# Reordered early-phase schedule on TensorE, ScalarE and VectorE, with the opening loads split over two queues

A Trainium2 kernel in raw Bass, reviewed for correctness before it was run.

## The reference

~~~python
import numpy as np
import jax
import jax.numpy as jnp
def _softmax(x, axis=-1):
    return jax.nn.softmax(x, axis=axis)
def _gelu(x):
    return jax.nn.gelu(x, approximate=True)
def _silu(x):
    return jax.nn.silu(x)
def _sigmoid(x):
    return jax.nn.sigmoid(x)
def _layernorm(x, axis=-1, eps=1e-05):
    m = jnp.mean(x, axis=axis, keepdims=True)
    v = jnp.var(x, axis=axis, keepdims=True)
    return (x - m) / jnp.sqrt(v + eps)
def _scatter_add(tgt, idx, src, axis=0):
    return tgt.at[idx].add(src)
def _segment_sum(src, seg, n):
    return jax.ops.segment_sum(src, seg, n)
kernel_name = 'mk_cond_resid_d1_seqx_r2_7f8ea8'
def setup_inputs(seed: int=0):
    np.random.seed(seed)
    _w = jnp.asarray
    def _rec_inputs():
        import jax
        import jax.numpy as jnp
        _rk = jax.random.key(seed)
        x = -5.722e-05 + 0.9998 * jax.random.normal(jax.random.fold_in(_rk, 1), (2, 2048, 512), jnp.float32)
        _lenS = 2048 - jax.random.randint(jax.random.fold_in(_rk, 7), (2,), 0, max(1, 2048 // 4) + 1, jnp.int32)
        _lenS2 = 2048 - jax.random.randint(jax.random.fold_in(_rk, 8), (2,), 0, max(1, 2048 // 4) + 1, jnp.int32)
        cond_1024 = -0.0142567 + 1.00875 * jax.random.normal(jax.random.fold_in(_rk, 11), (2, 512), jnp.float32)
        return (x, cond_1024)
    x, cond_1024 = _rec_inputs()
    def _L0_cond_setup():
        import jax, jax.numpy as jnp
        import numpy as np
        MODEL_DIM = 512
        NUM_HEADS = 16
        HEAD_DIM = MODEL_DIM // NUM_HEADS
        BATCH = 16
        KEY_LEN = 2048
        key = jax.random.key(seed)
        ks = jax.random.split(key, 10)
        u = lambda k, shape: jax.random.uniform(k, shape, jnp.float32, -0.5, 0.5)
        return {'hidden_states': jax.random.normal(ks[0], (BATCH, 1, MODEL_DIM), jnp.float32), 'key_value_states': jax.random.normal(ks[1], (BATCH, KEY_LEN, MODEL_DIM), jnp.float32), 'Wq': u(ks[2], (MODEL_DIM, MODEL_DIM)), 'bq': u(ks[3], (MODEL_DIM,)), 'Wk': u(ks[4], (MODEL_DIM, MODEL_DIM)), 'bk': u(ks[5], (MODEL_DIM,)), 'Wv': u(ks[6], (MODEL_DIM, MODEL_DIM)), 'bv': u(ks[7], (MODEL_DIM,)), 'Wo': u(ks[8], (MODEL_DIM, MODEL_DIM)), 'bo': u(ks[9], (MODEL_DIM,))}
    _L0_cond_all = _L0_cond_setup()
    _L0_cond_in = {k: v for k, v in _L0_cond_all.items() if k in ('Wq', 'bq', 'Wk', 'bk', 'Wv', 'bv', 'Wo', 'bo')}
    del _L0_cond_all
    return {'x': x, 'cond_1024': cond_1024, 'L0_cond_Wq': _L0_cond_in['Wq'], 'L0_cond_bq': _L0_cond_in['bq'], 'L0_cond_Wk': _L0_cond_in['Wk'], 'L0_cond_bk': _L0_cond_in['bk'], 'L0_cond_Wv': _L0_cond_in['Wv'], 'L0_cond_bv': _L0_cond_in['bv'], 'L0_cond_Wo': _L0_cond_in['Wo'], 'L0_cond_bo': _L0_cond_in['bo']}
def reference(x, cond_1024, L0_cond_Wq, L0_cond_bq, L0_cond_Wk, L0_cond_bk, L0_cond_Wv, L0_cond_bv, L0_cond_Wo, L0_cond_bo):
    import jax
    import jax.numpy as jnp
    def _L0_cond_ref(hidden_states, key_value_states, Wq, bq, Wk, bk, Wv, bv, Wo, bo):
        import jax, jax.numpy as jnp
        import numpy as np
        MODEL_DIM = 512
        NUM_HEADS = 16
        HEAD_DIM = MODEL_DIM // NUM_HEADS
        BATCH = 16
        KEY_LEN = 2048
        B, K = (key_value_states.shape[0], key_value_states.shape[1])
        H, Dh = (NUM_HEADS, HEAD_DIM)
        q = hidden_states @ Wq.T + bq
        k = key_value_states @ Wk.T + bk
        v = key_value_states @ Wv.T + bv
        q = q.reshape(B, 1, H, Dh).transpose(0, 2, 1, 3)
        k = k.reshape(B, K, H, Dh).transpose(0, 2, 1, 3)
        v = v.reshape(B, K, H, Dh).transpose(0, 2, 1, 3)
        q = q / jnp.sqrt(jnp.asarray(Dh, q.dtype))
        scores = jnp.einsum('bhqd,bhkd->bhqk', q, k)[:, :, 0, :]
        attn = jnp.clip(scores, 0.0, 1.0)
        context = attn[..., None] * v
        context = context.transpose(0, 2, 1, 3).reshape(B, K, H * Dh)
        output = context @ Wo.T + bo
        return output
    x = x + _L0_cond_ref(cond_1024[:, None, :], x, L0_cond_Wq, L0_cond_bq, L0_cond_Wk, L0_cond_bk, L0_cond_Wv, L0_cond_bv, L0_cond_Wo, L0_cond_bo)
    return x
_drawn_inputs = setup_inputs
def setup_inputs(seed=0):
    import zlib
    import numpy as np
    out = dict(_drawn_inputs(seed))
    spreads = {}
    factors = {'L0_cond_bo': 5.945}
    for name, (base, spread) in spreads.items():
        noise = np.random.default_rng([zlib.crc32(name.encode()), seed]).standard_normal(out[name].shape)
        drawn = base * np.exp(spread * noise) if base else spread * noise
        out[name] = jnp.asarray(drawn.astype(out[name].dtype))
    for name, factor in factors.items():
        out[name] = (out[name] * factor).astype(out[name].dtype)
    return out
~~~

## The kernel before

This version passed the check below.

Parts that the change does not touch are left out, as marked.

~~~python
from contextlib import ExitStack
import numpy as np
import concourse.bass as bass
from concourse import mybir
P = 128
BATCH = 2
LEN = 2048
D = 512
HEADS = 16
HEAD_DIM = D // HEADS
KT = D // P
MT = D // P
NT = D // P
ROWS = 512
REP = P // HEADS
SUPERS = 4
HALF = 2 * ROWS
WBLOCK = 2 * 256
WARM_UP = 11
SCALE = float(HEAD_DIM) ** -0.5
ROW_HI, ROW_LO, ROW_SMALL = 0, HEADS, 2 * HEADS
C_SELECT = 0
C_SAME = C_SELECT + P
C_HEAD = C_SAME + P
C_LO = C_HEAD + HEADS
C_FOLD = C_LO + 1
C_PAIR = C_FOLD + BATCH * HEADS
C_ALL = C_PAIR + BATCH
F32 = mybir.dt.float32
F32R = mybir.dt.float32r
ALU = mybir.AluOpType
ACT = mybir.ActivationFunctionType
# ... lines 33 to 35 left out
FIRST_PHASE_KINDS = (B11, B21, T3, B22)
VALUES, OUTPUTS = "values", "outputs"
PHASES = ((VALUES, 0), (VALUES, 1), (OUTPUTS, 0), (VALUES, 2), (OUTPUTS, 1), (VALUES, 3), (OUTPUTS, 2), (OUTPUTS, 3))
LAST = len(PHASES) - 1
VALUES_AT = [PHASES.index((VALUES, s)) for s in range(SUPERS)]
OUTPUTS_AT = [PHASES.index((OUTPUTS, s)) for s in range(SUPERS)]
def made(kind, phase):
    return phase + (kind in FIRST_PHASE_KINDS)
def build(nc, x_t, wv_t, wo_t, wq_t, wk_t, cond_t, columns, constants, out_t):
    with ExitStack() as ctx:
        def sb(name, shape, dtype=F32):
            return ctx.enter_context(nc.sbuf_tensor(name, shape, dtype))
        def sem(name):
            return ctx.enter_context(nc.semaphore(name))
# ... lines 50 to 78 left out
        wo_raw, wo_sums = work[2][:, 0:2, :], work[2][:, 2:4, :]
        def wblock(raw, n):
            return raw.rearrange("p t (b n) -> p (t b) n", n=WBLOCK)[:, n, :]
        def wq_raw(k):
# ... lines 83 to 87 left out
        banks = [ctx.enter_context(nc.psum_tensor(name, [P, 2, ROWS], F32)) for name in ("bank_x", "bank_y", "bank_z")]
        score_bank = [ctx.enter_context(nc.psum_tensor(f"score_bank{h}", [P, ROWS], F32)) for h in range(2)]
# ... lines 90 to 95 left out
        def side(phase):
            return banks[1 - phase % 2]
        last_bank = banks[2]
        wv_loaded = [sem(f"wv_loaded{n}") for n in range(4)]
        wo_loaded = sem("wo_loaded")
        small_loaded = sem("small_loaded")
        wq_loaded = [sem(f"wq_loaded{k}") for k in range(KT)]
        wk_loaded = [sem(f"wk_loaded{m}") for m in range(MT)]
        x_loaded = [sem(f"x_loaded{q}") for q in range(4)]
        x_first = [sem(f"x_first{k}") for k in range(2)]
        first_half_hi, first_half_lo = sem("first_half_hi"), sem("first_half_lo")
        x_t1_ready, x_t2_ready = sem("x_t1_ready"), sem("x_t2_ready")
        x_t3_ready, x_t4_ready = sem("x_t3_ready"), sem("x_t4_ready")
        residual_added = [sem(f"residual_added{q}") for q in range(4)]
        stored = [sem(f"stored{q}") for q in range(4)]
        warm_ready = sem("warm_ready")
        wv_sum_ready, wo_sum_ready = sem("wv_sum_ready"), sem("wo_sum_ready")
        wv_hi_ready, wv_lo_ready = sem("wv_hi_ready"), sem("wv_lo_ready")
        wo_hi_ready, wo_lo_ready = sem("wo_hi_ready"), sem("wo_lo_ready")
# ... lines 115 to 147 left out
        def raw(kind, phase):
            what, s = PHASES[phase]
            place = {B11: Q11, T3: Q12, B21: Q21, B22: Q22}
            if what == VALUES:
                return x_raw[:, place[kind], :] if kind in place else x_sum[:, :]
            return context_set(s)[:, place.get(kind, Q11), :]
        def flat(of, kind):
            return of[:, kind, :, :].rearrange("p t n -> p (t n)")
        def pair(of, q):
            return of[:, q, :].rearrange("p (t n) -> p t n", t=2)
        def score_number(s, half):
            return 2 * s + half
        def loads(q, s):
            return 16 * (s + (q != Q11))
        block = ctx.enter_context(nc.Block())
        @block.sync
        def _(sp):
            def load_x(s, q):
                sp.dma_start(x_raw[:, q, :], x_t[s, q]).then_inc(x_loaded[q], 16)
            def load_wv(n):
                sp.dma_start(wblock(wv_raw, n), wv_t[:, n, :]).then_inc(wv_loaded[n], 16)
            def reload_x(s, kind, q):
                before = VALUES_AT[s - 1]
                sp.wait_ge(hi_ready[kind], made(kind, before))
                sp.wait_ge(lo_ready[kind], made(kind, before))
                load_x(s, q)
            def next_x(s):
                if s > 1:
                    sp.wait_ge(lo_ready[T4], made(T4, VALUES_AT[s - 1]))
                reload_x(s, B11, Q11)
                reload_x(s, T3, Q12)
                reload_x(s, B22, Q22)
                reload_x(s, B21, Q21)
            def store(s, q):
                sp.wait_ge(residual_added[q], 16 * (s + 1))
                sp.dma_start(out_t[s, q], output_set(s)[:, q, :]).then_inc(stored[q], 16)
            load_wv(0)
            for k in range(2):
                at = slice(k * ROWS, (k + 1) * ROWS)
                sp.dma_start(x_raw[:, Q11, at], x_t[0, Q11, :, at]).then_inc(x_first[k], 16)
            load_wv(1)
            load_x(0, Q21)
            for to, of in ((cond[:, :, :], cond_t), (cols[:, :, :], columns), (const[:, :], constants)):
                sp.dma_start(to, of).then_inc(small_loaded, 16)
            load_wv(2)
            load_wv(3)
            load_x(0, Q12)
            load_x(0, Q22)
            for k in range(KT):
                sp.dma_start(wq_raw(k), wq_t[:, k, :]).then_inc(wq_loaded[k], 16)
            for m in range(MT):
                sp.dma_start(wk_raw(m), wk_t[:, m, :]).then_inc(wk_loaded[m], 16)
            sp.dma_start(wo_raw.rearrange("p t n -> p (t n)"), wo_t.rearrange("p b n -> p (b n)")).then_inc(wo_loaded, 16)
            next_x(1)
            next_x(2)
# ... lines 203 to 208 left out
            store(1, Q22)
            sp.wait_ge(hi_ready[T3], made(T3, VALUES_AT[3]))
            sp.wait_ge(lo_ready[T3], made(T3, VALUES_AT[3]))
            sp.dma_start(x_raw[:, Q12, :], x_t[3, Q12]).then_inc(x_loaded[Q12], 16)
            store(1, Q21)
            store(1, Q12)
# ... lines 215 to 218 left out
            for q, ready, count in ((Q11, out11_added, LAST), (Q22, out22_added, LAST)):
                sp.wait_ge(ready, count)
                sp.dma_start(out_t[3, q], output_set(3)[:, q, :]).then_inc(stored[q], 16)
            for j in range(2):
                sp.wait_ge(out21_ready, j + 1)
                sp.dma_start(out_t[3, Q21, :, j * ROWS:(j + 1) * ROWS],
                             output_set(3)[:, Q21, j * ROWS:(j + 1) * ROWS]).then_inc(stored[Q21], 16)
            for j in range(2):
                sp.wait_ge(out12_added, LAST + j)
                sp.dma_start(out_t[3, Q12, :, j * ROWS:(j + 1) * ROWS],
                             output_set(3)[:, Q12, j * ROWS:(j + 1) * ROWS]).then_inc(stored[Q12], 16)
            for q, count in ((Q11, SUPERS), (Q22, SUPERS), (Q21, SUPERS + 1), (Q12, SUPERS + 1)):
                sp.wait_ge(stored[q], 16 * count)
        @block.tensor
        def _(pe):
# ... lines 234 to 259 left out
            def product_b11(phase):
                if phase == 1:
                    pe.wait_ge(first_out, 4)
                wait(pe, out11_added, phase - 1)
                product(phase, B11, W11, grown(phase))
            def product_b21(phase):
                if phase == 1:
                    pe.wait_ge(first_out, 8)
                wait(pe, out21_copied, 2 * (phase - 1))
                product(phase, B21, W12, side(phase))
            def product_t2(phase):
                pe.wait_ge(b11_copied, 2 * phase)
                product(phase, T2, S2, grown(phase), grows=True)
            def product_t1(phase):
                if phase == 1:
                    pe.wait_ge(first_out, 6)
                wait(pe, out12_added, phase - 1)
                product(phase, T1, S1, last_bank)
            def product_t3(phase):
                pe.wait_ge(u2_copied, 2 * phase)
                product(phase, T3, S3, grown(phase), grows=True)
# ... lines 281 to 283 left out
            def product_b22(phase):
                pe.wait_ge(out22_added, phase)
                product(phase, B22, S4, last_bank, grows=True)
            def scores(s, half):
                bank, b = score_bank[half][:, :], s // 2
                wait(pe, relu_ready, score_number(s, half) - 1)
# ... lines 290 to 300 left out
                return mm
            def spread(s, half):
                pe.wait_ge(score_parts_ready, score_number(s, half) + 1)
                pe.matmul(score_bank[half][:, :], select[:, :], score_parts[:, :], start=True, stop=True).then_inc(spread_done, 1)
            def first_product(bank, form, count, kind, first, last, semaphore):
                for w, y in ((wv_hi, form_hi), (wv_hi, form_lo), (wv_lo, form_hi)):
# ... lines 307 to 310 left out
                    for k in range(2):
                        if w is wv_hi and count == 1 and kind == B11 and k == 0:
                            pe.wait_ge(first_half_hi if y is form_hi else first_half_lo, 1)
                        elif w is wv_hi:
                            pe.wait_ge(hi_ready[kind] if y is form_hi else lo_ready[kind], 1)
                        for j in range(2):
                            mm = pe.matmul(bank[:, j, :], w[:, form, k, j * P:(j + 1) * P], y[:, kind, k, :],
                                           start=first and w is wv_hi and y is form_hi and k == 0,
                                           stop=last and w is wv_lo and k == 1)
                            if semaphore is not None and w is wv_lo and k == 1:
                                mm.then_inc(semaphore, 1)
            def rows(out, vectors, hi_semaphore, lo_semaphore):
# ... lines 323 to 328 left out
                return mm
            pe.wait_ge(warm_ready, 1)
            for _ in range(WARM_UP):
                pe.matmul(last_bank[:, 0, :], warm[:, 0:P], warm[:, 0:ROWS], start=True, stop=True)
# ... lines 333 to 346 left out
            rows(a_rows_psum, q_parts, wk_hi_ready, wk_lo_ready).then_inc(a_rows_done, 1)
            pe.wait_ge(first_out, 2)
            first_product(banks[0], S3, 3, T3, True, False, None)
            pe.wait_ge(a_rows_ready, 1)
# ... lines 351 to 358 left out
            pe.wait_ge(c_ready, 1)
            scores(0, 0).then_inc(score_done, 1)
            product_t1(1)
            scores(0, 1).then_inc(score_done, 1)
            pe.wait_ge(select_ready, 1)
            spread(0, 0)
            for phase in range(1, LAST + 1):
                what, s = PHASES[phase]
                before, s_before = PHASES[phase - 1]
                product_b11(phase)
                if phase == 1:
                    spread(0, 1)
                else:
                    product_t4(phase - 1)
                    product_b22(phase - 1)
                    if before == VALUES:
                        scores(s_before, 1).then_inc(score_done, 1)
                product_b21(phase)
                if what == VALUES:
                    if s == 2:
                        pe.wait_ge(a_ready, 6)
                    scores(s, 0).then_inc(score_done, 1)
                if before == VALUES and phase > 1:
                    spread(s_before, 1)
                product_t2(phase)
                if what == VALUES:
                    spread(s, 0)
                if phase > 1:
                    product_t1(phase)
                product_t3(phase)
            product_t4(LAST)
            product_b22(LAST)
        @block.scalar
        def _(act):
            def hi(kind, phase):
                what, s = PHASES[phase]
                if what == VALUES:
                    semaphore, count = {
                        B11: (x_loaded[Q11], loads(Q11, s)), B21: (x_loaded[Q21], loads(Q21, s)),
                        B22: (x_loaded[Q22], loads(Q22, s)),
                        T1: (x_t1_ready, s), T2: (x_t2_ready, s), T3: (x_t3_ready, s), T4: (x_t4_ready, s)}[kind]
                    act.wait_ge(semaphore, count)
                else:
                    semaphore = {B11: context_ready[Q11], B21: context_ready[Q21], B22: context_ready[Q22],
                                 T1: c_t1_ready, T2: c_t2_ready, T3: c_t3_ready, T4: c_t4_ready}[kind]
                    act.wait_ge(semaphore, s + 1)
                before, s_before = PHASES[phase - 1]
                if phase == 1 and kind in (T1, T2):
                    act.wait_ge(a_rows_done, 1)
                elif before == VALUES and kind in FIRST_PHASE_KINDS:
                    act.wait_ge(score_done, score_number(s_before, kind in (T3, B22)) + 1)
                else:
                    wait(act, done[kind], 2 * (phase - 1))
                nc.scalar.copy(flat(form_hi, kind), raw(kind, phase)).then_inc(hi_ready[kind], 1)
            def home_free(phase, q):
                what, s = PHASES[phase]
                if what == VALUES and s == 1:
                    act.wait_ge(wv_lo_ready, 8)
                elif (what == VALUES and s > 1) or (what == OUTPUTS and s == 3):
                    old = OUTPUTS_AT[s - 2] if what == VALUES else OUTPUTS_AT[2]
                    for kind in {Q11: (T4,), Q12: (T3,), Q21: (B21, T4), Q22: (B22, T2, T3)}[q]:
                        act.wait_ge(lo_ready[kind], made(kind, old))
                elif s == 0:
                    act.wait_ge(wo_lo_ready, 7)
                else:
                    act.wait_ge(stored[q], 16 * s)
            def copy_out(phase, q, of, scale, semaphore, done_semaphore, done_count):
                what, s = PHASES[phase]
                bias = bv if what == VALUES else bo
                home_free(phase, q)
                for j in range(2):
                    act.wait_ge(done_semaphore, done_count + j + 1)
                    tile = 2 * (q in (Q21, Q22)) + j
                    nc.scalar.activation(result_set(phase)[:, q, j * ROWS:(j + 1) * ROWS], of[:, j, :], ACT.Identity,
                                         bias=bias[:, tile:tile + 1], scale=scale).then_inc(semaphore, 1)
            def copy_b11(phase):
                copy_out(phase, Q11, grown(phase), 1.0, b11_copied, done[B11], 2 * (phase - 1))
            def copy_u2(phase):
                copy_out(phase, Q12, grown(phase), -1.0, u2_copied, done[T2], 2 * (phase - 1))
            def copy_u3(phase):
                copy_out(phase, Q22, grown(phase), -1.0, u3_copied, done[T3], 2 * (phase - 1))
            def copy_out21(phase):
                copy_out(phase, Q21, grown(phase), 1.0, out21_copied, done[T4], 2 * (phase - 1))
            def round_scores(s, half):
                act.wait_ge(score_done, score_number(s, half) + 1)
                wait(act, score_parts_ready, score_number(s, half))
                nc.scalar.copy(score_hi[:, :], score_bank[half][:, :]).then_inc(score_hi_ready, 1)
            def relu_scores(s, half):
                act.wait_ge(spread_done, score_number(s, half) + 1)
                if s > 0:
                    for q in ((Q11, Q21), (Q12, Q22))[half]:
                        act.wait_ge(context_ready[q], s)
                b = s // 2
                nc.scalar.activation(relu[:, half, :], score_bank[half][:, :], ACT.Relu,
                                     bias=c_score[:, b:b + 1]).then_inc(relu_ready, 1)
            def first_hi(kind, q):
                act.wait_ge(x_loaded[q], 16)
                nc.scalar.copy(flat(form_hi, kind), x_raw[:, q, :]).then_inc(hi_ready[kind], 1)
            def wv_part(form, n):
                act.wait_ge(wv_loaded[n], 16)
                nc.scalar.copy(flat(wv_hi, form), wblock(wv_raw, n)).then_inc(wv_hi_ready, 1)
            def wv_sum_part(form, n):
                act.wait_ge(wv_sum_ready, n + 1)
                nc.scalar.copy(flat(wv_hi, form), wblock(wv_sums, n)).then_inc(wv_hi_ready, 1)
            def first_values(q, bank, count):
                for j in range(2):
                    act.wait_ge(first_done, count + j + 1)
                    tile = 2 * (q in (Q21, Q22)) + j
                    nc.scalar.activation(context_set(0)[:, q, j * ROWS:(j + 1) * ROWS], bank[:, j, :], ACT.Identity,
                                         bias=bv[:, tile:tile + 1], scale=1.0).then_inc(first_out, 1)
            def first_half(k):
                act.wait_ge(x_first[k], 16)
                return nc.scalar.copy(form_hi[:, B11, k, :], x_raw[:, Q11, k * ROWS:(k + 1) * ROWS])
            def wo_part(form, n):
                act.wait_ge(wo_loaded, 16)
                nc.scalar.copy(flat(wo_hi, form), wblock(wo_raw, n)).then_inc(wo_hi_ready, 1)
            def wo_sum_part(form, n):
                act.wait_ge(wo_sum_ready, n + 1)
                nc.scalar.copy(flat(wo_hi, form), wblock(wo_sums, n)).then_inc(wo_hi_ready, 1)
            first_half(0).then_inc(first_half_hi, 1)
            wv_part(W11, 0)
            first_half(1).then_inc(hi_ready[B11], 1)
            wv_part(W12, 1)
            first_hi(B21, Q21)
            wv_part(S3, 2)
            wv_part(W22, 3)
            first_hi(T3, Q12)
            first_hi(B22, Q22)
            act.wait_ge(small_loaded, 48)
            first_values(Q11, banks[0], 0)
            for k in range(KT):
                act.wait_ge(wq_loaded[k], 16)
                nc.scalar.copy(qk_tile(form_hi, k), wq_raw(k)).then_inc(wq_hi_ready, 1)
            wv_sum_part(S1, 0)
            wv_sum_part(S2, 1)
            wv_sum_part(S4, 2)
            first_values(Q21, banks[1], 2)
            act.wait_ge(q_rows_done, 1)
            nc.scalar.copy(q_rows, q_rows_psum[:, :]).then_inc(q_rows_ready, 1)
            for m in range(MT):
                act.wait_ge(wk_loaded[m], 16)
                nc.scalar.copy(qk_tile(form_hi, m), wk_raw(m)).then_inc(wk_hi_ready, 1)
            wo_part(W11, 0)
            wo_part(W12, 1)
            act.wait_ge(wq_lo_ready, KT)
            first_values(Q12, banks[2], 4)
            act.wait_ge(a_rows_done, 1)
            nc.scalar.copy(a_rows, a_rows_psum[:, :]).then_inc(a_rows_ready, 1)
            hi(T1, 1)
            wo_sum_part(S1, 0)
            wo_sum_part(S2, 1)
            first_values(Q22, banks[0], 6)
            wv_sum_part(S3, 3)
            round_scores(0, 0)
            hi(B11, 1)
            hi(B21, 1)
            hi(T2, 1)
            hi(T3, 1)
            hi(B22, 1)
            round_scores(0, 1)
            relu_scores(0, 0)
            copy_b11(1)
            relu_scores(0, 1)
            hi(T4, 1)
            round_scores(1, 0)
            hi(B11, 2)
            hi(B21, 2)
            copy_u2(1)
            relu_scores(1, 0)
            wo_sum_part(S3, 2)
            wo_part(W22, 3)
            wo_sum_part(S4, 3)
            copy_u3(1)
            hi(T1, 2)
            hi(T2, 2)
            for phase in range(2, LAST + 1):
                what, s = PHASES[phase]
                before, s_before = PHASES[phase - 1]
                copy_b11(phase)
                copy_out21(phase - 1)
                if phase == 2:
                    round_scores(1, 1)
                hi(T4, phase)
                if before == VALUES and phase > 2:
                    round_scores(s_before, 1)
                hi(B22, phase)
                hi(T3, phase)
                if before == VALUES:
                    relu_scores(s_before, 1)
                if what == VALUES:
                    round_scores(s, 0)
                if phase < LAST:
                    hi(B11, phase + 1)
                    hi(B21, phase + 1)
# ... lines 553 to 561 left out
        def _(pool):
            def add_residual(s, q, semaphore, count):
                pool.wait_ge(semaphore, count)
                pool.dma_start(output_set(s)[:, q, :], x_t[s, q], accum_op=ALU.add).then_inc(residual_added[q], 16)
            nc.gpsimd.memset(score_parts[:, :].bitcast(F32), 0.0).then_inc(zeros_ready, 1)
            nc.gpsimd.memset(score_hi[:, :].bitcast(F32), 0.0).then_inc(zeros_ready, 1)
# ... lines 568 to 578 left out
        def _(dve):
            def lo_part(to, of, hi):
                return nc.vector.tensor_tensor(to, of, hi.bitcast(F32), ALU.subtract)
            def lo(kind, phase):
                dve.wait_ge(hi_ready[kind], made(kind, phase))
                lo_part(flat(form_lo, kind), raw(kind, phase), flat(form_hi, kind)).then_inc(lo_ready[kind], 1)
            def split_scores(s, half):
                number = score_number(s, half)
                dve.wait_ge(score_hi_ready, number + 1)
                wait(dve, spread_done, number)
                nc.vector.scalar_tensor_tensor(
                    out=score_parts[:, :], in0=score_hi[:, :].bitcast(F32), scalar=const[:, C_LO:C_LO + 1],
                    in1=score_bank[half][:, :], op0=ALU.mult, op1=ALU.add).then_inc(score_parts_ready, 1)
            def context(s, q, semaphore, count):
                half = q in (Q12, Q22)
                dve.wait_ge(semaphore, count)
# ... lines 595 to 598 left out
            def add_out(phase, q, bank, kind, copied, semaphore):
                dve.wait_ge(done[kind], 2 * phase)
                dve.wait_ge(copied, 2 * phase)
                to = pair(result_set(phase), q)
                nc.vector.tensor_tensor(to, bank[:, :, :], to, ALU.add).then_inc(semaphore, 1)
            def add_out11(phase):
                add_out(phase, Q11, side(phase), B21, b11_copied, out11_added)
            def add_out22(phase):
                add_out(phase, Q22, last_bank, T1, u3_copied, out22_added)
            def add_out12(phase):
                add_out(phase, Q12, last_bank, B22, u2_copied, out12_added)
            def context_t1(phase):
                s = PHASES[phase][1]
                dve.wait_ge(hi_ready[B11], made(B11, phase))
                dve.wait_ge(context_ready[Q11], s + 1)
                dve.wait_ge(context_ready[Q12], s + 1)
                blocks = context_set(s)
                nc.vector.tensor_tensor(blocks[:, Q11, :], blocks[:, Q11, :], blocks[:, Q12, :], ALU.add).then_inc(c_t1_ready, 1)
            def context_t3(phase):
                s = PHASES[phase][1]
                dve.wait_ge(context_ready[Q22], s + 1)
                blocks = context_set(s)
                nc.vector.tensor_tensor(blocks[:, Q12, :], blocks[:, Q12, :], blocks[:, Q22, :], ALU.add).then_inc(c_t3_ready, 1)
            def context_t2(phase):
                s = PHASES[phase][1]
                dve.wait_ge(hi_ready[T1], made(T1, phase))
                dve.wait_ge(c_t1_ready, s + 1)
                blocks = context_set(s)
                nc.vector.tensor_tensor(blocks[:, Q11, :], blocks[:, Q11, :], blocks[:, Q22, :], ALU.add).then_inc(c_t2_ready, 1)
            def context_t4(phase):
                s = PHASES[phase][1]
                dve.wait_ge(hi_ready[T2], made(T2, phase))
                dve.wait_ge(c_t2_ready, s + 1)
                dve.wait_ge(context_ready[Q21], s + 1)
                blocks = context_set(s)
                nc.vector.tensor_tensor(blocks[:, Q11, :], blocks[:, Q11, :], blocks[:, Q21, :], ALU.add).then_inc(c_t4_ready, 1)
            def x_t1(phase):
                s = PHASES[phase][1]
                dve.wait_ge(x_loaded[Q11], loads(Q11, s))
                dve.wait_ge(x_loaded[Q12], loads(Q12, s))
                nc.vector.tensor_tensor(x_sum[:, :], x_raw[:, Q11, :], x_raw[:, Q12, :], ALU.add).then_inc(x_t1_ready, 1)
            def x_t3(phase):
                s = PHASES[phase][1]
                dve.wait_ge(x_loaded[Q22], loads(Q22, s))
                nc.vector.tensor_tensor(x_raw[:, Q12, :], x_raw[:, Q12, :], x_raw[:, Q22, :], ALU.add).then_inc(x_t3_ready, 1)
            def x_t2(phase):
                s = PHASES[phase][1]
                dve.wait_ge(hi_ready[T1], made(T1, phase))
                dve.wait_ge(x_t1_ready, s)
                nc.vector.tensor_tensor(x_sum[:, :], x_sum[:, :], x_raw[:, Q22, :], ALU.add).then_inc(x_t2_ready, 1)
            def x_t4(phase):
                s = PHASES[phase][1]
                dve.wait_ge(hi_ready[T2], made(T2, phase))
                dve.wait_ge(x_t2_ready, s)
                dve.wait_ge(x_loaded[Q21], loads(Q21, s))
                nc.vector.tensor_tensor(x_sum[:, :], x_sum[:, :], x_raw[:, Q21, :], ALU.add).then_inc(x_t4_ready, 1)
            def add_x(q, copied):
                dve.wait_ge(copied, 2 * LAST)
                if q == Q12:
                    dve.wait_ge(x_loaded[Q12], loads(Q12, SUPERS))
                to = output_set(3)[:, q, :]
                nc.vector.tensor_tensor(to, to, x_raw[:, q, :], ALU.add).then_inc(x_added, 1)
            def first_lo(kind, q):
                dve.wait_ge(hi_ready[kind], 1)
                lo_part(flat(form_lo, kind), x_raw[:, q, :], flat(form_hi, kind)).then_inc(lo_ready[kind], 1)
            def wv_part(form, n, count):
                dve.wait_ge(wv_hi_ready, count)
                lo_part(flat(wv_lo, form), wblock(wv_raw, n), flat(wv_hi, form)).then_inc(wv_lo_ready, 1)
            def wv_sum_part(form, n, count):
                dve.wait_ge(wv_hi_ready, count)
                lo_part(flat(wv_lo, form), wblock(wv_sums, n), flat(wv_hi, form)).then_inc(wv_lo_ready, 1)
            def wo_part(form, of, n, count):
                dve.wait_ge(wo_hi_ready, count)
                lo_part(flat(wo_lo, form), wblock(of, n), flat(wo_hi, form)).then_inc(wo_lo_ready, 1)
            def first_half(k):
                return lo_part(form_lo[:, B11, k, :], x_raw[:, Q11, k * ROWS:(k + 1) * ROWS], form_hi[:, B11, k, :])
            def wv_sum(n, a, b, op):
                nc.vector.tensor_tensor(wblock(wv_sums, n), a, b, op).then_inc(wv_sum_ready, 1)
            def wo_sum(n, a, b, op):
                nc.vector.tensor_tensor(wblock(wo_sums, n), a, b, op).then_inc(wo_sum_ready, 1)
            nc.vector.memset(work[0][:, 0, 0:ROWS], 0.0).then_inc(warm_ready, 1)
            dve.wait_ge(first_half_hi, 1)
            first_half(0).then_inc(first_half_lo, 1)
            wv_part(W11, 0, 1)
            dve.wait_ge(hi_ready[B11], 1)
            first_half(1).then_inc(lo_ready[B11], 1)
            wv_part(W12, 1, 2)
            first_lo(B21, Q21)
            wv_part(S3, 2, 3)
            wv_part(W22, 3, 4)
# ... lines 689 to 697 left out
            dve.wait_ge(zeros_ready, 4)
            nc.vector.tensor_copy(cond_parts[:, :, 0:BATCH], cond[:, :, :]).then_inc(cond_hi_ready, 1)
            dve.wait_ge(cond_hi_ready, 1)
            lo_part(cond_parts[:, :, BATCH:2 * BATCH], cond[:, :, :], cond_parts[:, :, 0:BATCH]).then_inc(cond_ready, 1)
# ... lines 702 to 720 left out
            dve.wait_ge(q_ready, 1)
            nc.vector.tensor_copy(q_parts[:, :, 0:BATCH * HEADS], q_heads[:, :, :]).then_inc(q_hi_ready, 1)
            dve.wait_ge(q_hi_ready, 1)
            lo_part(q_parts[:, :, BATCH * HEADS:2 * BATCH * HEADS], q_heads[:, :, :],
# ... lines 725 to 739 left out
            dve.wait_ge(a_done, 1)
            nc.vector.tensor_copy(a_full[:, 0:KT, :], a_psum).then_inc(a_full_ready, 1)
            dve.wait_ge(a_full_ready, 1)
            nc.vector.tensor_tensor(a_full[:, KT:KT + 2, :], a_full[:, 2:4, :], a_full[:, 0:2, :], ALU.subtract).then_inc(a_full_ready, 1)
            dve.wait_ge(a_full_ready, 2)
            for b in range(BATCH):
# ... lines 746 to 756 left out
            x_t3(1)
            x_t2(1)
            wo_part(S1, wo_sums, 0, 3)
            wo_part(S2, wo_sums, 1, 4)
            wv_sum_part(S3, 3, 8)
            split_scores(0, 0)
            lo(B11, 1)
            lo(B21, 1)
            lo(T2, 1)
            lo(T3, 1)
            lo(B22, 1)
            split_scores(0, 1)
            context(0, Q11, first_out, 2)
            x_t4(1)
            context(0, Q21, first_out, 4)
            add_out11(1)
            lo(T4, 1)
            split_scores(1, 0)
            lo(B11, 2)
            lo(B21, 2)
            context(0, Q12, first_out, 6)
            context(0, Q22, first_out, 8)
            add_out22(1)
            context_t1(2)
            wo_part(S3, wo_sums, 2, 5)
            lo(T1, 2)
            context(1, Q11, out11_added, 1)
            context_t3(2)
            context_t2(2)
            wo_part(W22, wo_raw, 3, 6)
            wo_part(S4, wo_sums, 3, 7)
            lo(T2, 2)
            for phase in range(2, LAST + 1):
                what, s = PHASES[phase]
                before, s_before = PHASES[phase - 1]
                if phase == 2:
                    split_scores(1, 1)
                if what == OUTPUTS:
                    context_t4(phase)
                else:
                    x_t4(phase)
                lo(T4, phase)
                if before == VALUES:
                    context(s_before, Q21, out21_copied, 2 * (phase - 1))
                add_out12(phase - 1)
                if before == VALUES and phase > 2:
                    split_scores(s_before, 1)
                lo(B22, phase)
                lo(T3, phase)
                if phase == LAST:
                    add_x(Q11, b11_copied)
                    dve.wait_ge(x_added, 1)
                add_out11(phase)
                if what == VALUES:
                    split_scores(s, 0)
                if phase < LAST:
# ... lines 813 to 817 left out
                if phase < LAST and PHASES[phase + 1][0] == OUTPUTS:
                    context_t1(phase + 1)
                elif phase < LAST:
                    x_t1(phase + 1)
                if phase < LAST:
                    lo(T1, phase + 1)
                if what == VALUES:
                    context(s, Q11, out11_added, phase)
                if phase < LAST and PHASES[phase + 1][0] == OUTPUTS:
                    context_t3(phase + 1)
                    context_t2(phase + 1)
                elif phase < LAST:
                    x_t3(phase + 1)
                    x_t2(phase + 1)
                if phase == LAST:
                    add_x(Q12, u2_copied)
                    add_x(Q22, u3_copied)
                    dve.wait_ge(x_added, 3)
                add_out22(phase)
                if phase < LAST:
                    lo(T2, phase + 1)
            for j in range(2):
                dve.wait_ge(done[T4], 2 * LAST - 1 + j)
                at = slice(j * ROWS, (j + 1) * ROWS)
                nc.vector.scalar_tensor_tensor(
                    out=output_set(3)[:, Q21, at], in0=grown(LAST)[:, j, :], scalar=bo[:, 2 + j:3 + j],
                    in1=x_raw[:, Q21, at], op0=ALU.add, op1=ALU.add).then_inc(out21_ready, 1)
            for j in range(2):
                dve.wait_ge(done[B22], 2 * LAST - 1 + j)
                to = output_set(3)[:, Q12, j * ROWS:(j + 1) * ROWS]
                nc.vector.tensor_tensor(to, last_bank[:, j, :], to, ALU.add).then_inc(out12_added, 1)
def constant_columns():
    const = np.zeros((P, C_ALL), np.float32)
# ... lines 851 to 867 left out
def kernel(x, cond_1024, L0_cond_Wq, L0_cond_bq, L0_cond_Wk, L0_cond_bk, L0_cond_Wv, L0_cond_bv, L0_cond_Wo,
# ... lines 869 to 889 left out
    ins = [nc.dram_tensor(name, a.shape, mybir.dt.from_np(a.dtype), kind="ExternalInput").ap()
           for name, a in laid.items()]
    out = nc.dram_tensor("out_t", (SUPERS, 4, P, HALF), F32, kind="ExternalOutput").ap()
# ... lines 893 to 897 left out
~~~

## The change

The change shortens the start of the kernel and closes gaps in phases 1 to 3. The first two `Wv` blocks are loaded from the ScalarE queue while SyncE brings in the first quarter of `x` as one transfer, so `x_first` disappears and `loads(s)` becomes uniform. Phases 1 and 2 are written out by hand on ScalarE and VectorE so that splits, score rounding, copies out of PSUM and context products are issued closer to when TensorE needs them. TensorE's phase 1 order and the place of `add_out22` in the later loop are adjusted to match.

~~~diff
--- before.py
+++ after.py
@@ -15,9 +15,9 @@
 REP = P // HEADS
 SUPERS = 4
 HALF = 2 * ROWS
 WBLOCK = 2 * 256
-WARM_UP = 11
+WARM_UP = 10
 SCALE = float(HEAD_DIM) ** -0.5
 ROW_HI, ROW_LO, ROW_SMALL = 0, HEADS, 2 * HEADS
 C_SELECT = 0
 C_SAME = C_SELECT + P
@@ -101,9 +101,8 @@
         small_loaded = sem("small_loaded")
         wq_loaded = [sem(f"wq_loaded{k}") for k in range(KT)]
         wk_loaded = [sem(f"wk_loaded{m}") for m in range(MT)]
         x_loaded = [sem(f"x_loaded{q}") for q in range(4)]
-        x_first = [sem(f"x_first{k}") for k in range(2)]
         first_half_hi, first_half_lo = sem("first_half_hi"), sem("first_half_lo")
         x_t1_ready, x_t2_ready = sem("x_t1_ready"), sem("x_t2_ready")
         x_t3_ready, x_t4_ready = sem("x_t3_ready"), sem("x_t4_ready")
         residual_added = [sem(f"residual_added{q}") for q in range(4)]
@@ -156,10 +155,10 @@
         def pair(of, q):
             return of[:, q, :].rearrange("p (t n) -> p t n", t=2)
         def score_number(s, half):
             return 2 * s + half
-        def loads(q, s):
-            return 16 * (s + (q != Q11))
+        def loads(s):
+            return 16 * (s + 1)
         block = ctx.enter_context(nc.Block())
         @block.sync
         def _(sp):
             def load_x(s, q):
@@ -180,13 +179,9 @@
                 reload_x(s, B21, Q21)
             def store(s, q):
                 sp.wait_ge(residual_added[q], 16 * (s + 1))
                 sp.dma_start(out_t[s, q], output_set(s)[:, q, :]).then_inc(stored[q], 16)
-            load_wv(0)
-            for k in range(2):
-                at = slice(k * ROWS, (k + 1) * ROWS)
-                sp.dma_start(x_raw[:, Q11, at], x_t[0, Q11, :, at]).then_inc(x_first[k], 16)
-            load_wv(1)
+            load_x(0, Q11)
             load_x(0, Q21)
             for to, of in ((cond[:, :, :], cond_t), (cols[:, :, :], columns), (const[:, :], constants)):
                 sp.dma_start(to, of).then_inc(small_loaded, 16)
             load_wv(2)
@@ -373,30 +368,34 @@
                     product_b22(phase - 1)
                     if before == VALUES:
                         scores(s_before, 1).then_inc(score_done, 1)
                 product_b21(phase)
-                if what == VALUES:
+                if what == VALUES and phase > 1:
                     if s == 2:
                         pe.wait_ge(a_ready, 6)
                     scores(s, 0).then_inc(score_done, 1)
                 if before == VALUES and phase > 1:
                     spread(s_before, 1)
                 product_t2(phase)
-                if what == VALUES:
-                    spread(s, 0)
-                if phase > 1:
+                if phase == 1:
+                    scores(1, 0).then_inc(score_done, 1)
+                    product_t3(1)
+                    spread(1, 0)
+                else:
+                    if what == VALUES:
+                        spread(s, 0)
                     product_t1(phase)
-                product_t3(phase)
+                    product_t3(phase)
             product_t4(LAST)
             product_b22(LAST)
         @block.scalar
         def _(act):
             def hi(kind, phase):
                 what, s = PHASES[phase]
                 if what == VALUES:
                     semaphore, count = {
-                        B11: (x_loaded[Q11], loads(Q11, s)), B21: (x_loaded[Q21], loads(Q21, s)),
-                        B22: (x_loaded[Q22], loads(Q22, s)),
+                        B11: (x_loaded[Q11], loads(s)), B21: (x_loaded[Q21], loads(s)),
+                        B22: (x_loaded[Q22], loads(s)),
                         T1: (x_t1_ready, s), T2: (x_t2_ready, s), T3: (x_t3_ready, s), T4: (x_t4_ready, s)}[kind]
                     act.wait_ge(semaphore, count)
                 else:
                     semaphore = {B11: context_ready[Q11], B21: context_ready[Q21], B22: context_ready[Q22],
@@ -466,16 +465,18 @@
                     tile = 2 * (q in (Q21, Q22)) + j
                     nc.scalar.activation(context_set(0)[:, q, j * ROWS:(j + 1) * ROWS], bank[:, j, :], ACT.Identity,
                                          bias=bv[:, tile:tile + 1], scale=1.0).then_inc(first_out, 1)
             def first_half(k):
-                act.wait_ge(x_first[k], 16)
+                act.wait_ge(x_loaded[Q11], 16)
                 return nc.scalar.copy(form_hi[:, B11, k, :], x_raw[:, Q11, k * ROWS:(k + 1) * ROWS])
             def wo_part(form, n):
                 act.wait_ge(wo_loaded, 16)
                 nc.scalar.copy(flat(wo_hi, form), wblock(wo_raw, n)).then_inc(wo_hi_ready, 1)
             def wo_sum_part(form, n):
                 act.wait_ge(wo_sum_ready, n + 1)
                 nc.scalar.copy(flat(wo_hi, form), wblock(wo_sums, n)).then_inc(wo_hi_ready, 1)
+            for n in range(2):
+                act.dma_start(wblock(wv_raw, n), wv_t[:, n, :]).then_inc(wv_loaded[n], 16)
             first_half(0).then_inc(first_half_hi, 1)
             wv_part(W11, 0)
             first_half(1).then_inc(hi_ready[B11], 1)
             wv_part(W12, 1)
@@ -512,35 +513,46 @@
             round_scores(0, 0)
             hi(B11, 1)
             hi(B21, 1)
             hi(T2, 1)
+            round_scores(0, 1)
+            relu_scores(0, 0)
             hi(T3, 1)
             hi(B22, 1)
-            round_scores(0, 1)
-            relu_scores(0, 0)
             copy_b11(1)
             relu_scores(0, 1)
-            hi(T4, 1)
-            round_scores(1, 0)
             hi(B11, 2)
             hi(B21, 2)
             copy_u2(1)
-            relu_scores(1, 0)
+            round_scores(1, 0)
+            hi(T4, 1)
             wo_sum_part(S3, 2)
             wo_part(W22, 3)
             wo_sum_part(S4, 3)
             copy_u3(1)
+            relu_scores(1, 0)
             hi(T1, 2)
+            copy_b11(2)
+            copy_out21(1)
             hi(T2, 2)
-            for phase in range(2, LAST + 1):
+            round_scores(1, 1)
+            hi(T3, 2)
+            relu_scores(1, 1)
+            hi(T4, 2)
+            hi(B22, 2)
+            hi(B11, 3)
+            hi(B21, 3)
+            copy_u2(2)
+            copy_u3(2)
+            hi(T1, 3)
+            hi(T2, 3)
+            for phase in range(3, LAST + 1):
                 what, s = PHASES[phase]
                 before, s_before = PHASES[phase - 1]
                 copy_b11(phase)
                 copy_out21(phase - 1)
-                if phase == 2:
-                    round_scores(1, 1)
                 hi(T4, phase)
-                if before == VALUES and phase > 2:
+                if before == VALUES:
                     round_scores(s_before, 1)
                 hi(B22, phase)
                 hi(T3, phase)
                 if before == VALUES:
@@ -633,14 +645,14 @@
                 blocks = context_set(s)
                 nc.vector.tensor_tensor(blocks[:, Q11, :], blocks[:, Q11, :], blocks[:, Q21, :], ALU.add).then_inc(c_t4_ready, 1)
             def x_t1(phase):
                 s = PHASES[phase][1]
-                dve.wait_ge(x_loaded[Q11], loads(Q11, s))
-                dve.wait_ge(x_loaded[Q12], loads(Q12, s))
+                dve.wait_ge(x_loaded[Q11], loads(s))
+                dve.wait_ge(x_loaded[Q12], loads(s))
                 nc.vector.tensor_tensor(x_sum[:, :], x_raw[:, Q11, :], x_raw[:, Q12, :], ALU.add).then_inc(x_t1_ready, 1)
             def x_t3(phase):
                 s = PHASES[phase][1]
-                dve.wait_ge(x_loaded[Q22], loads(Q22, s))
+                dve.wait_ge(x_loaded[Q22], loads(s))
                 nc.vector.tensor_tensor(x_raw[:, Q12, :], x_raw[:, Q12, :], x_raw[:, Q22, :], ALU.add).then_inc(x_t3_ready, 1)
             def x_t2(phase):
                 s = PHASES[phase][1]
                 dve.wait_ge(hi_ready[T1], made(T1, phase))
@@ -649,14 +661,14 @@
             def x_t4(phase):
                 s = PHASES[phase][1]
                 dve.wait_ge(hi_ready[T2], made(T2, phase))
                 dve.wait_ge(x_t2_ready, s)
-                dve.wait_ge(x_loaded[Q21], loads(Q21, s))
+                dve.wait_ge(x_loaded[Q21], loads(s))
                 nc.vector.tensor_tensor(x_sum[:, :], x_sum[:, :], x_raw[:, Q21, :], ALU.add).then_inc(x_t4_ready, 1)
             def add_x(q, copied):
                 dve.wait_ge(copied, 2 * LAST)
                 if q == Q12:
-                    dve.wait_ge(x_loaded[Q12], loads(Q12, SUPERS))
+                    dve.wait_ge(x_loaded[Q12], loads(SUPERS))
                 to = output_set(3)[:, q, :]
                 nc.vector.tensor_tensor(to, to, x_raw[:, q, :], ALU.add).then_inc(x_added, 1)
             def first_lo(kind, q):
                 dve.wait_ge(hi_ready[kind], 1)
@@ -675,9 +687,9 @@
             def wv_sum(n, a, b, op):
                 nc.vector.tensor_tensor(wblock(wv_sums, n), a, b, op).then_inc(wv_sum_ready, 1)
             def wo_sum(n, a, b, op):
                 nc.vector.tensor_tensor(wblock(wo_sums, n), a, b, op).then_inc(wo_sum_ready, 1)
-            nc.vector.memset(work[0][:, 0, 0:ROWS], 0.0).then_inc(warm_ready, 1)
+            nc.vector.memset(work[0][:, 0, 0:ROWS], 1.0).then_inc(warm_ready, 1)
             dve.wait_ge(first_half_hi, 1)
             first_half(0).then_inc(first_half_lo, 1)
             wv_part(W11, 0, 1)
             dve.wait_ge(hi_ready[B11], 1)
@@ -762,45 +774,61 @@
             split_scores(0, 0)
             lo(B11, 1)
             lo(B21, 1)
             lo(T2, 1)
+            split_scores(0, 1)
             lo(T3, 1)
             lo(B22, 1)
-            split_scores(0, 1)
             context(0, Q11, first_out, 2)
+            context(0, Q21, first_out, 4)
             x_t4(1)
-            context(0, Q21, first_out, 4)
             add_out11(1)
-            lo(T4, 1)
-            split_scores(1, 0)
             lo(B11, 2)
             lo(B21, 2)
+            split_scores(1, 0)
             context(0, Q12, first_out, 6)
+            lo(T4, 1)
             context(0, Q22, first_out, 8)
-            add_out22(1)
             context_t1(2)
             wo_part(S3, wo_sums, 2, 5)
+            add_out22(1)
             lo(T1, 2)
             context(1, Q11, out11_added, 1)
             context_t3(2)
             context_t2(2)
+            add_out12(1)
             wo_part(W22, wo_raw, 3, 6)
+            lo(T2, 2)
+            split_scores(1, 1)
+            lo(T3, 2)
+            context_t4(2)
             wo_part(S4, wo_sums, 3, 7)
-            lo(T2, 2)
-            for phase in range(2, LAST + 1):
+            lo(T4, 2)
+            context(1, Q21, out21_copied, 2)
+            lo(B22, 2)
+            add_out11(2)
+            lo(B11, 3)
+            lo(B21, 3)
+            context(1, Q12, out12_added, 1)
+            add_out22(2)
+            context(1, Q22, out22_added, 1)
+            x_t1(3)
+            lo(T1, 3)
+            x_t3(3)
+            x_t2(3)
+            lo(T2, 3)
+            for phase in range(3, LAST + 1):
                 what, s = PHASES[phase]
                 before, s_before = PHASES[phase - 1]
-                if phase == 2:
-                    split_scores(1, 1)
                 if what == OUTPUTS:
                     context_t4(phase)
                 else:
                     x_t4(phase)
                 lo(T4, phase)
                 if before == VALUES:
                     context(s_before, Q21, out21_copied, 2 * (phase - 1))
                 add_out12(phase - 1)
-                if before == VALUES and phase > 2:
+                if before == VALUES:
                     split_scores(s_before, 1)
                 lo(B22, phase)
                 lo(T3, phase)
                 if phase == LAST:
@@ -824,17 +852,19 @@
                 if what == VALUES:
                     context(s, Q11, out11_added, phase)
                 if phase < LAST and PHASES[phase + 1][0] == OUTPUTS:
                     context_t3(phase + 1)
+                    add_out22(phase)
                     context_t2(phase + 1)
                 elif phase < LAST:
                     x_t3(phase + 1)
+                    add_out22(phase)
                     x_t2(phase + 1)
-                if phase == LAST:
+                else:
                     add_x(Q12, u2_copied)
                     add_x(Q22, u3_copied)
                     dve.wait_ge(x_added, 3)
-                add_out22(phase)
+                    add_out22(phase)
                 if phase < LAST:
                     lo(T2, phase + 1)
             for j in range(2):
                 dve.wait_ge(done[T4], 2 * LAST - 1 + j)
~~~

## The check

The check is the build for the chip, then a run in the instruction-level simulator with its race detector on. The run must end, and the outputs must be finite and agree with the reference within bounds. The ways it can end:

A. it passes
B. a data race: two accesses to the same memory (SBUF, PSUM or DRAM) that nothing orders, a PSUM bank conflict among them
C. a semaphore race: a wait that different increments can meet, or an increment or clear that is not ordered with a wait and can change what the wait sees
D. deadlock or hang: instructions wait on each other for ever, whether the build finds the cycle, the simulator stops, or the run times out
E. NaN or inf turns up in an output or on the way
F. wrong values: finite, but they differ from the reference by more than the check allows
G. a read of memory that was never written or still holds another tile's data, or an access out of bounds
H. the build refuses the kernel: no space, an operand or instruction that the hardware rules do not allow, or a check of the builder such as low-precision accumulation
I. the chip stops the program with an error

## The review, before the run

**Loads.** `load_x(0, Q11)` now adds 16 to `x_loaded[Q11]`, so `loads(s) = 16 * (s + 1)` is right for all four quarters. `add_x` still waits for 80. `first_half` waits for 16, and the reload of Q11 waits for `hi_ready[B11]` and `lo_ready[B11]`, so a later load cannot meet that wait. The `wv_raw` blocks 0 and 1 were unguarded at the start before and still are. Each has its own semaphore. Safe.

**Warm-up.** The fill changes from 0.0 to 1.0 and the count from 11 to 10. The first visible product groups begin with `start=True`, so the residue in `last_bank` is overwritten. Low risk.

**Score chain.** `score_hi` is guarded by `wait(act, score_parts_ready, number)`, `score_parts` by `wait(dve, spread_done, number)`, and the banks by `relu_ready >= number - 1`. With `scores(1, 0)` after `product_t2(1)`, `hi(B11, 2)` needs `score_done >= 3`. TensorE gets there using `b11_copied` 2 and `relu_ready` 1, both produced earlier on ScalarE. Safe.

**Shared forms and x.** `hi` keeps its waits for `done[kind]`, `score_done` or, for T1 and T2 in phase 1, `a_rows_done`, and `lo` waits for `hi_ready`. `x_sum` is rewritten by `x_t1(3)` only after its wait for `x_loaded[Q11]` 48, and SyncE issues that load only after its wait for `lo_ready[T4]` 1, which `lo(T4, 1)` raises. The in-place context sums keep their waits. No new unordered pair was found.

**The hand-written phase 2, the least trusted place.** The Trainium skill's page "PSUM — Partial Sum Buffer" says that the ScalarE and VectorE queues are strict FIFO, so an unmet wait holds everything behind it.

ScalarE now runs `hi(T1, 2)`, `copy_b11(2)`, `copy_out21(1)`, `hi(T2, 2)`. `copy_b11(2)` calls `copy_out`, which first calls `home_free(2, Q11)`. `PHASES[2]` is `(OUTPUTS, 0)`, so the branch taken is `elif s == 0: act.wait_ge(wo_lo_ready, 7)`. It protects `wo_raw` and `wo_sums`, whose memory takes the first output set.

`wo_lo_ready` rises once per VectorE `wo_part`. The `wo_hi_ready` thresholds fix the order: W11 and W12 are 1 and 2, S1 is 3, S2 is 4, S3 is 5, W22 is 6, S4 is 7. ScalarE makes exactly seven `wo` high parts, so the value 7 needs `wo_part(S4, wo_sums, 3, 7)`.

VectorE now runs `wo_part(W22, wo_raw, 3, 6)`, `lo(T2, 2)`, `split_scores(1, 1)`, `lo(T3, 2)`, `context_t4(2)`, and only then `wo_part(S4, ...)`. `lo(T2, 2)` waits for `hi_ready[T2] >= made(T2, 2)`. T2 is not in `FIRST_PHASE_KINDS`, so that is 2. `hi(T2, 1)` gives 1, and the second increment comes only from `hi(T2, 2)`, which stands behind `copy_b11(2)` on ScalarE.

The cycle is: `copy_b11(2)` needs S4's low part; that is behind `lo(T2, 2)`; that needs `hi(T2, 2)`; that is behind `copy_b11(2)`. ScalarE holds at `wo_lo_ready` 6 of 7 and VectorE at `hi_ready[T2]` 1 of 2. TensorE then stops at `product_b21(2)`, since `out21_copied` needs `copy_out21(1)`, also behind the blocked copy.

The earlier order had no cycle. ScalarE issued `hi(T2, 2)` before `copy_b11(2)`, and VectorE ran `wo_part(S4, ...)` before `lo(T2, 2)`.

**Is the point reached?** Yes. ScalarE's waits up to `hi(T1, 2)` are met: `spread_done` 3, `done[T3]` 2, `c_t1_ready` 1, `done[T1]` 2. VectorE gets past `add_out12(1)`, because TensorE finishes `product_b22(1)` using `out22_added` 1, `u3_copied` 2 and the T4 split. No other engine increments either semaphore, and no earlier race was found.

**Numerics and build.** The arithmetic, shapes and dtypes of the phase work are unchanged.

Chances: A 2, B 2, C 1, D 92, E 0.5, F 1, G 0.5, H 0.5, I 0.5.

Forecast: D

## The result

The version deadlocked.

~~~text
DeadlockException: Deadlock detected!
simulate(): machine quiescent with 6 timeline(s) still parked — deadlock:
  core 0 I-1339: parked on SemWait { wait: SyncWait { sync_type: semaphore, id: 138, ant_name: Some("wo_lo_ready"), wait_mode: sem_ge_imm, wait_value: Some(7), wait_reg: None }, receive_overhead_ns: 4 }
  core 0 I-1627: parked on SemWait { wait: SyncWait { sync_type: semaphore, id: 189, ant_name: Some("out11_added"), wait_mode: sem_ge_imm, wait_value: Some(2), wait_reg: None }, receive_overhead_ns: 8 }
  core 0 I-1824: parked on SemWait { wait: SyncWait { sync_type: semaphore, id: 164, ant_name: Some("hi_ready2"), wait_mode: sem_ge_imm, wait_value: Some(2), wait_reg: None }, receive_overhead_ns: 7 }
  core 0 I-1826: parked on DeviceAcquire { device: Engine { engine: DVE, component: WAIT_STAGE }, role: OTHER, parts: DeviceParts { mask: 65535, mode: 0 } }
  core 0 I-525: parked on SemWait { wait: SyncWait { sync_type: semaphore, id: 188, ant_name: Some("out21_copied"), wait_mode: sem_ge_imm, wait_value: Some(2), wait_reg: None }, receive_overhead_ns: 12 }
  core 0 I-96: parked on SemWait { wait: SyncWait { sync_type: semaphore, id: 124, ant_name: Some("residual_added0"), wait_mode: sem_ge_imm, wait_value: Some(16), wait_reg: None }, receive_overhead_ns: 0 }
  Core 0: DVE waits for ACT, ACT waits for DVE.
  Core 0: DVE is stuck at I-1824 (TensorTensor, kernel.py:593): hi_ready2 (Sem164) is 1 and must be >= 2. ACT I-1350 (TensorCopy, kernel.py:411) would add 1, but comes 7 instructions after I-1339, where ACT is stuck; 5 more instructions would add to it.
  Core 0: ACT is stuck at I-1339 (EventSemaphore, just before kernel.py:431): wo_lo_ready (Sem138) is 6 and must be >= 7. DVE I-1835 (TensorTensor, kernel.py:593) would add 1, but comes 6 instructions after I-1824, where DVE is stuck.
  Core 0: SP is stuck at I-96 (DMACopy, kernel.py:182): residual_added0 (Sem124) is 0 and must be >= 16. PL I-1627 (DMACopy, kernel.py:577) would add 16, but PL is stuck at it; 2 more instructions would add to it.
  Core 0: PL is stuck at I-1627 (DMACopy, kernel.py:577): out11_added (Sem189) is 1 and must be >= 2. DVE I-1845 (TensorTensor, kernel.py:615) would add 1, but comes 12 instructions after I-1824, where DVE is stuck; 5 more instructions would add to it.
  Core 0: PE is stuck at I-525 (EventSemaphore, just before kernel.py:248): out21_copied (Sem188) is 0 and must be >= 2. ACT I-1345 (Activation, kernel.py:431) would add 1, but comes 4 instructions after I-1339, where ACT is stuck; 11 more instructions would add to it.
~~~

## The repair

A later version passed the same check. Against the failing version:

~~~diff
--- before.py
+++ after.py
@@ -412,19 +412,20 @@
             def home_free(phase, q):
                 what, s = PHASES[phase]
                 if what == VALUES and s == 1:
                     act.wait_ge(wv_lo_ready, 8)
                 elif (what == VALUES and s > 1) or (what == OUTPUTS and s == 3):
                     old = OUTPUTS_AT[s - 2] if what == VALUES else OUTPUTS_AT[2]
                     for kind in {Q11: (T4,), Q12: (T3,), Q21: (B21, T4), Q22: (B22, T2, T3)}[q]:
                         act.wait_ge(lo_ready[kind], made(kind, old))
                 elif s == 0:
-                    act.wait_ge(wo_lo_ready, 7)
+                    act.wait_ge(wo_sum_ready, 4)
+                    act.wait_ge(wo_lo_ready, {Q11: 2, Q12: 6, Q21: 4, Q22: 7}[q])
                 else:
                     act.wait_ge(stored[q], 16 * s)
             def copy_out(phase, q, of, scale, semaphore, done_semaphore, done_count):
                 what, s = PHASES[phase]
                 bias = bv if what == VALUES else bo
                 home_free(phase, q)
                 for j in range(2):
                     act.wait_ge(done_semaphore, done_count + j + 1)
                     tile = 2 * (q in (Q21, Q22)) + j
~~~

## Why

**The cycle.** ScalarE issues, in this order: `hi(T1, 2)`, `copy_b11(2)`, `copy_out21(1)`, `hi(T2, 2)`. VectorE issues: `wo_part(W22, wo_raw, 3, 6)`, `lo(T2, 2)`, `split_scores(1, 1)`, `lo(T3, 2)`, `context_t4(2)`, `wo_part(S4, wo_sums, 3, 7)`.

- `copy_b11(2)` enters `copy_out`, which calls `home_free(2, Q11)`. `PHASES[2]` is `(OUTPUTS, 0)`, so the line taken is `act.wait_ge(wo_lo_ready, 7)`. The seventh increment is that of `wo_part(S4, ...)`.
- On VectorE, `wo_part(S4, ...)` comes after `lo(T2, 2)`. `lo(T2, 2)` waits for `hi_ready[T2] >= 2`, because T2 is not in `FIRST_PHASE_KINDS`.
- The second increment of `hi_ready[T2]` comes from `hi(T2, 2)`. On ScalarE that stands after `copy_b11(2)`.

ScalarE therefore waits for VectorE and VectorE for ScalarE. The tool gives the same values: `wo_lo_ready` is 6 and must reach 7, and `hi_ready2` is 1 and must reach 2. It places each missing increment behind the other engine's stuck instruction: I-1835 comes 6 after I-1824, and I-1350 comes 7 after I-1339.

The other three are victims. TensorE waits for `out21_copied` 2, which needs `copy_out21(1)`. The GpSimd queue waits for `out11_added` 2. SyncE waits for `residual_added0`, which the GpSimd queue would raise.

**Why the earlier order ran.** VectorE issued `wo_part(S4, wo_sums, 3, 7)` before `lo(T2, 2)`, and ScalarE issued `hi(T2, 2)` before `copy_b11(2)`. The new schedule reversed both pairs and kept the old threshold.

**The repair.** It leaves both orders alone and narrows the wait. The shown views put `wo_raw` in quarters 0 and 1 of `work[2]` and `wo_sums` in quarters 2 and 3. One quarter holds two `WBLOCK` blocks. The new table fits that layout:

- Q11 needs 2, the splits of W11 and W12, raw blocks 0 and 1.
- Q12 needs 6, the split of W22, raw block 3.
- Q21 needs 4, the splits of S1 and S2.
- Q22 needs 7, the splits of S3 and S4.

The entry `Q11: 2` breaks the cycle, since `wo_lo_ready` already stands at 6 there. `copy_u2(2)` then needs 6, and W22 precedes `lo(T2, 2)`. Only `copy_u3(2)` needs 7, and it comes after `hi(T2, 2)`, `round_scores(1, 1)` and `hi(T3, 2)`, so VectorE can reach S4.

`act.wait_ge(wo_sum_ready, 4)` does not break the cycle. The old value 7 implied that all four sums were made. This line restates that requirement. The repair is a cure: each copy still waits for the recorded splits of the blocks that it overwrites.

**Other ways, not run.** Moving `wo_part(S4, wo_sums, 3, 7)` back before `lo(T2, 2)` would also remove this cycle. Moving only `hi(T2, 2)` ahead of `copy_b11(2)` would not be enough: `split_scores(1, 1)` also precedes S4, and its `round_scores(1, 1)` would still be behind `copy_b11(2)`.

**Not involved.** The split loads, `loads(s)`, the warm-up values, TensorE's phase 1 order and the moved `add_out22` play no part in the cycle.

**Unsettled.** The definitions of `result_set` and the exact operands of the `wo_sum` calls are in lines left out, so the mapping from quarters to blocks is inferred from the views and the repair's table.

## On a chip

It would hang on a chip as well: each engine waits for an increment that stands behind the other's wait, and no other instruction that would add to it can run. This rests on the code's two orders and on the Trainium skill's page "Debugging Trainium Hangs", which lists unsatisfiable semaphore waits as a cause of hangs. No chip run is shown.

## The review in hindsight

The forecast was right, with the right cause. The deciding step was to resolve the branch in `home_free` for `(OUTPUTS, 0)` and turn `act.wait_ge(wo_lo_ready, 7)` into a named producer by counting the `wo_part` calls. It then placed that producer and `lo(T2, 2)` on VectorE, and `copy_b11(2)` and `hi(T2, 2)` on ScalarE.

The predicted stops match the tool: "`wo_lo_ready` 6 of 7", "`hi_ready[T2]` 1 of 2", and TensorE held at `product_b21(2)` by `out21_copied`.

It also checked the main waits on the way to the cycle on both engines, which argues against an earlier stop. It did not say that `split_scores(1, 1)` ahead of S4 closes a second cycle through `round_scores(1, 1)`. That bears on which reorderings would repair the kernel, not on the forecast.

## What to carry to other kernels

When work is reordered on two in-order engines, resolve every threshold hidden in a helper such as `home_free` to the exact producing instruction. Then check that nothing ahead of that producer waits for something behind the waiter. A wait for "all parts done" that guards a buffer's reuse can tie unrelated work together. When it is narrowed to the region being overwritten, check that every read and write of that region which the old count implied is still waited for, as `wo_sum_ready` is here, and that the increments come in a fixed order, so that a smaller count names particular parts.
